# A change to a kernel

A Trainium2 kernel in Tile for eight cores. Each change is traced through the code before it is run; then its result is given, and at the end why.

## The inputs

From the reference program:

~~~python
kernel_name = 'mk_cond_resid_d2_seqx_r4_6558fc'
~~~

The reference program's inputs, by name, type and shape, before any split over the cores:

~~~text
x: bfloat16 [2, 1024, 256]
cond_256: bfloat16 [2, 64]
L0_cond_q_right: bfloat16 [4, 64]
L0_cond_spectral_gate: bfloat16 [1, 1, 1, 64]
L1_cond_Wq: bfloat16 [256, 256]
L1_cond_Wk: bfloat16 [256, 256]
L1_cond_Wv: bfloat16 [256, 256]
L1_cond_Wo: bfloat16 [256, 256]
L1_cond_g1w: bfloat16 [256, 64]
L1_cond_g1b: bfloat16 [256]
L1_cond_b1w: bfloat16 [256, 64]
L1_cond_b1b: bfloat16 [256]
L1_cond_g2w: bfloat16 [256, 64]
L1_cond_g2b: bfloat16 [256]
L1_cond_b2w: bfloat16 [256, 64]
L1_cond_b2b: bfloat16 [256]
L1_cond_gate_w: bfloat16 [1024, 256]
L1_cond_hid_w: bfloat16 [1024, 256]
L1_cond_out_w: bfloat16 [256, 1024]
~~~

## The kernel

This version passes the check below. Lines that stand in the diff are not repeated here, as marked.

~~~python
# ... lines 1 to 3 stand in the diff
from concourse import mybir
from concourse.libnrt import PhysicalAddress
from concourse.replica_groups import get_dma_mask_from_physical, logical_to_physical_core_id
BF = mybir.dt.bfloat16
F32 = mybir.dt.float32
I32 = mybir.dt.int32
ACT = mybir.ActivationFunctionType
OP = mybir.AluOpType
AX = mybir.AxisListType
# ... lines 13 to 21 stand in the diff
    rx = np.zeros((4, 4, 4), np.float32)
    rx[0] = np.eye(4)
    rx[1] = [[0, -1, 0, 0], [1, 0, 0, 0], [0, 0, 0, 1], [0, 0, -1, 0]]
    rx[2] = [[0, 0, -1, 0], [0, 0, 0, -1], [1, 0, 0, 0], [0, 1, 0, 0]]
    rx[3] = [[0, 0, 0, -1], [0, 0, 1, 0], [0, -1, 0, 0], [1, 0, 0, 0]]
    rx[1:] *= -1.0
    tab = np.zeros((128, C_END), np.float32)
    tab[:, C_ID:C_ID + 128] = np.eye(128)
    eye = np.eye(4)
    for p in range(128):
        jj = p // 64
        tab[p, C_DG + p % 64] = 1.0
# ... lines 34 to 40 stand in the diff
        s[1, 0:16] = ls.reshape(16)
# ... lines 42 to 58 stand in the diff
        cp = es.enter_context(tc.tile_pool(name="cp", bufs=1))
        wk = es.enter_context(tc.tile_pool(name="wk", bufs=2))
        pp = es.enter_context(tc.tile_pool(name="pp", bufs=4))
        ps = es.enter_context(tc.tile_pool(name="ps", bufs=2, space=bass.MemoryType.PSUM))
        po = es.enter_context(tc.tile_pool(name="po", bufs=1, space=bass.MemoryType.PSUM))
        pm = es.enter_context(tc.tile_pool(name="pm", bufs=2, space=bass.MemoryType.PSUM))
        ct = lambda shape, dt, name: cp.tile(shape, dt, name=name)
# ... lines 66 to 139 stand in the diff
        A = ct([128, 2, 256], BF, "A")
        A2 = ct([128, 2, 256], BF, "A2")
        dg = tab[:, C_DG:C_DG + 64].rearrange("p (o c) -> p o c", o=1).broadcast_to([128, 4, 64])
# ... lines 143 to 428 stand in the diff
                    v.tensor_copy(PT[:], t16)
# ... lines 430 to 445 stand in the diff
                             in_=land[:, 1:8].rearrange("p r q d -> p (r q) d"))
            else:
                pa = PhysicalAddress.from_phys(root, node_id=arm.node_id_4)
                mask = get_dma_mask_from_physical(arm.pa.phys, root)
                cc.remote_dma(land[:, r], res[:], remote_sem=recv, pid=pa.pnc, routing_id=pa.rid,
                              dma_engine_mask=mask)
~~~

## The check

Each version is built for the chip and then run in the instruction-level simulator with its race detector on. The run must end, and the outputs must be finite and agree with the reference within bounds. A version can fail by a data race, a semaphore race, a deadlock, NaN or inf, wrong values, a read of memory that it has not written, or a refusal by the build. The simulator fills memory that was never written with NaN and refuses most reads of bytes that still belong to an earlier tile. Tile gives a tile its slot at its first write; tiles of one tag take their slots in the order in which the code first writes them, while other ready work may be reordered; a deadlock over slots is found when the kernel is built. The race detector takes semaphore waits and drains, with what follows from them, as order. Queue order serves between TensorE's matmuls and transposes, except in the row-tile case below; on another engine it does not order a compute instruction's write after an earlier compute instruction's read, whatever the distance. It also counts as data races, when nothing orders them, two engines on one PSUM bank and 32-partition quadrant, reads included; two matmuls from different row tiles of one tiling mode into one bank and quadrant; and two Pool instructions in which different Q7 cores both read or both write the same 16 partitions, the cores being counted from each operand's start partition. A wait on an engine's compute instruction covers its earlier compute instructions. Most reads of SBUF or PSUM bytes last written under another tensor's name are refused, padding included.

## Change 1, to the kernel above

~~~diff
--- before.py
+++ after.py
@@ -1,3 +1,4 @@
+import ml_dtypes
 import numpy as np
 from contextlib import ExitStack
 import concourse.bass as bass
@@ -13,9 +14,15 @@
 ET = mybir.EngineType
 D_LO, D_HI = 1e-20, 1e30
 def input_shard_spec():
-    return {"x": ("core_a", ("core_b", "hbm"), None)}
-C_ID, C_DG, C_EYE, C_MSK, C_SEL = 0, 128, 192, 200, 202
-N_SEL = 33
+    own = ("core_b", "hbm")
+    return {
+        "x": ("core_a", own, None),
+        "L1_cond_gate_w": (own, None),
+        "L1_cond_hid_w": (own, None),
+        "L1_cond_out_w": (None, own),
+    }
+C_ID, C_DG, C_EYE, C_MSK, C_SEL = 0, 128, 192, 200, 208
+N_SEL = 32
 C_END = C_SEL + 2 * N_SEL
 def _const_table():
     ls = np.array([[0, -1, -1, -1], [1, 0, -1, 1], [1, 1, 0, -1], [1, -1, 1, 0]], np.float32)
@@ -34,7 +41,7 @@
         for i in range(4):
             for jt in range(2):
                 tab[p, C_EYE + i * 2 + jt] = eye[i, 2 * jt + jj]
-        tab[p, C_MSK + (p // 16) % 2] = 0.25
+        tab[p, C_MSK + p // 16] = 0.25
     for jj in range(2):
         s = tab[:, C_SEL + jj * N_SEL:]
         s[0, 0:16] = eye.reshape(16)
@@ -42,17 +49,15 @@
         for i in range(4):
             for jt in range(2):
                 s[2 + i, 16 + jt * 4:20 + jt * 4] = rx[i].T[2 * jt + jj]
-        s[6, 24] = 1.0
-        s[0, 25] = s[1, 26] = 1.0
+        s[0, 24] = s[1, 25] = 1.0
         for i in range(4):
-            s[2 + i, 29 + i] = 1.0
+            s[2 + i, 28 + i] = 1.0
     return tab
 def kernel(tc, ins, outs):
     nc = tc.nc
     x = ins["x"].rearrange("b t d -> (b t) d")
     out = outs[0].rearrange("b t d -> (b t) d")
     W = lambda n: ins["L1_cond_" + n]
-    import ml_dtypes
     table = nc.inline_tensor(_const_table().astype(ml_dtypes.bfloat16), name="const_table")
     pe, a, v, g, sp = nc.tensor, nc.scalar, nc.vector, nc.gpsimd, nc.sync
     with ExitStack() as es:
@@ -66,74 +71,93 @@
         wt_ = lambda shape, dt, name: wk.tile(shape, dt, tag=name, name=name)
         def pmt(name="pmt"):
             return pm.tile([128, 512], F32, tag="m", name=name)
+        def pst(name="S"):
+            return ps.tile([128, 1024], F32, tag="S", name=name)
         land = ct([128, 8, 2, 256], BF, "land")
         KR = ct([128, 3, 512], BF, "KR")
         VR = ct([128, 3, 544], BF, "VR")
+        FR = ct([128, 3, 1536], BF, "FR")
         cc = es.enter_context(tc.collective(replica_groups=[list(range(8))],
-                                            shared_outs=[land[:], KR[:], VR[:]], sems=2))
-        kvsem, recv = cc.sems
-        qn = ct([7, 64], BF, "qn")
+                                            shared_outs=[land[:], KR[:], VR[:], FR[:]], sems=3))
+        kvsem, fsem, recv = cc.sems
+        main = tc.manual_schedule(engines={ET.PE, ET.Activation, ET.DVE, ET.Pool, ET.SP})
+        main.__enter__()
+        qn = ct([6, 64], BF, "qn")
+        gt = ct([1, 64], BF, "gt")
         tab = ct([128, C_END], BF, "tab")
         xs = ct([128, 2, 256], BF, "xs")
         gw = ct([128, 4, 2, 64], BF, "gw")
         gb = ct([128, 4, 2], BF, "gb")
         tb = ct([128, 64], BF, "tb")
-        wn = {n: ct([128, 2, 256], BF, n) for n in ["Wq", "Wk", "Wv", "Wo"]}
-        wn["gate_w"] = ct([128, 8, 256], BF, "gate_w")
-        wn["hid_w"] = ct([128, 8, 256], BF, "hid_w")
-        wn["out_w"] = ct([128, 2, 1024], BF, "out_w")
+        wn = {n: ct([128, 2, 256], BF, n) for n in ["Wq", "Wk", "Wv", "Wo", "gate_w", "hid_w", "out_w"]}
         qp = lambda n: W(n).rearrange("(q p) d -> p q d", p=128)
+        qb = lambda n: W(n).rearrange("(q p) -> p q", p=128)
+        sp.dma_start(out=tab[:], in_=table[:, :])
+        a.dma_start(out=qn[0:2], in_=ins["cond_256"][:, :])
         sp.dma_start(out=qn[2:6], in_=ins["L0_cond_q_right"][:, :])
-        a.dma_start(out=qn[0:2], in_=ins["cond_256"][:, :])
-        a.dma_start(out=qn[6:7], in_=ins["L0_cond_spectral_gate"].rearrange("a b c d -> (a b c) d"))
-        sp.dma_start(out=tab[:], in_=table[:, :])
+        a.dma_start(out=gt[:], in_=ins["L0_cond_spectral_gate"].rearrange("a b c d -> (a b c) d"))
         sp.dma_start(out=xs[:], in_=x.rearrange("(q p) d -> p q d", p=128))
+        for i, n in enumerate(["g1", "b1"]):
+            g.dma_start(out=gw[:, i], in_=qp(n + "w"))
         a.dma_start(out=wn["Wq"][:], in_=qp("Wq"))
         a.dma_start(out=wn["Wk"][:], in_=qp("Wk"))
-        a.preload_act_table_set("natural_log_exp_and_others")
+        a.dma_start(out=wn["Wv"][:], in_=qp("Wv"))
         bat = sp.snap(sp.partition_id() // 4)
         sp.dma_start(out=tb[:], in_=ins["cond_256"][bass.ds(bat, 1), :].partition_broadcast(128))
-        sp.dma_start(out=wn["Wv"][:], in_=qp("Wv"))
-        for i, n in enumerate(["g1", "b1", "g2", "b2"]):
-            g.dma_start(out=gw[:, i], in_=qp(n + "w"))
-            g.dma_start(out=gb[:, i], in_=W(n + "b").rearrange("(q p) -> p q", p=128))
-        for n in ["Wo", "gate_w", "hid_w", "out_w"]:
+        for i, n in enumerate(["g1", "b1"]):
+            sp.dma_start(out=gb[:, i], in_=qb(n + "b"))
+        a.preload_act_table_set("exp_and_others")
+        for n in ["gate_w", "hid_w", "out_w", "Wo"]:
             sp.dma_start(out=wn[n][:], in_=qp(n))
+        for i, n in ((2, "g2"), (3, "b2")):
+            sp.dma_start(out=gw[:, i], in_=qp(n + "w"))
+            sp.dma_start(out=gb[:, i], in_=qb(n + "b"))
         ident = tab[:, C_ID:C_ID + 128]
-        epsq = ct([128, 1], F32, "epsq")
-        epsn = ct([128, 1], F32, "epsn")
+        jk = ct([128, 512], BF, "jk")
         ones = ct([128, 1], BF, "ones")
         VA = ct([128, 544], BF, "VA")
         VAv = VA[:].rearrange("p (k h d) -> p k h d", k=2, h=16)
-        v.memset(epsq[:], 1e-8)
-        v.memset(epsn[:], 1e-6)
+        v.memset(jk[:], 0.0)
         v.memset(ones[:], 1.0)
-        mhalf = ct([128, 1], F32, "mhalf")
+        mhalf = ct([128, 2], F32, "mhalf")
         v.memset(mhalf[:], -0.5)
         v.memset(VAv[:, :, :, 16:17], 1.0)
+        def rsqrt(dst, src, eps):
+            g.tensor_scalar(src, src, eps, None, OP.add)
+            g.tensor_tensor(dst, src, mhalf[:, 0:dst.shape[1]], OP.pow)
+        oA = po.tile([128, 512], F32, tag="O0", name="oA")
+        oB = po.tile([128, 512], F32, tag="O1", name="oB")
+        def warm(k, n=512):
+            for _ in range(k):
+                pe.matmul(oA[:, 0:n], jk[:, 0:128], jk[:, 0:n], start=True, stop=True)
+        warm(6)
         tq = pmt("tq")
         for jj in range(2):
-            pe.matmul(tq[64 * jj:64 * jj + 64, 0:N_SEL], qn[:], tab[0:7, C_SEL + jj * N_SEL:C_SEL + (jj + 1) * N_SEL],
+            r = slice(64 * jj, 64 * jj + 64)
+            pe.matmul(tq[r, 0:N_SEL], qn[:], tab[0:6, C_SEL + jj * N_SEL:C_SEL + (jj + 1) * N_SEL],
                       start=True, stop=True)
+        tg = pmt("tg")
+        for jj in range(2):
+            r = slice(64 * jj, 64 * jj + 64)
+            pe.matmul(tg[r, 0:1], gt[:], ones[0:1, :], start=True, stop=True)
         qs = ct([128, N_SEL], F32, "qs")
         v.tensor_copy(qs[:], tq[:, 0:N_SEL])
         sq = ct([128, 2, 4], F32, "sq")
-        q8 = qs[:, 25:33].rearrange("p (a b) -> p a b", a=2)
+        q8 = qs[:, 24:32].rearrange("p (a b) -> p a b", a=2)
         v.tensor_mul(sq[:], q8, q8)
         nn = ct([128, 2], F32, "nn")
-        v.tensor_reduce(nn[:], sq[:], AX.X, OP.add)
-        lnn = ct([128, 2], F32, "lnn")
-        lns = ct([128, 1], F32, "lns")
-        rs = ct([128, 1], F32, "rs")
-        a.activation(lnn[:], nn[:], ACT.Ln, bias=epsq[:], accum_out=lns[:])
-        a.activation(rs[:], lns[:], ACT.Exp, scale=-0.5)
         prod = ct([128, 4, 2, 4], F32, "prod")
         Lb = qs[:, 0:16].rearrange("p (i o k) -> p i o k", i=4, o=1).broadcast_to([128, 4, 2, 4])
         Rb = qs[:, 16:24].rearrange("p (o j k) -> p o j k", o=1, j=2).broadcast_to([128, 4, 2, 4])
+        M8 = ct([128, 8], F32, "M8")
+        rn = ct([128, 2], F32, "rn")
+        rs = ct([128, 1], F32, "rs")
         v.tensor_tensor(prod[:], Lb, Rb, OP.mult)
-        M8 = ct([128, 8], F32, "M8")
+        v.tensor_reduce(nn[:], sq[:], AX.X, OP.add)
+        rsqrt(rn[:], nn[:], 1e-8)
         v.tensor_reduce(M8[:].rearrange("p (i j) -> p i j", i=4), prod[:], AX.X, OP.add)
-        v.tensor_scalar(M8[:], M8[:], qs[:, 24:25], None, OP.mult)
+        v.tensor_scalar(M8[:], M8[:], tg[:, 0:1], None, OP.mult)
+        v.tensor_mul(rs[:], rn[:, 0:1], rn[:, 1:2])
         M = ct([128, 4, 2], BF, "M")
         v.scalar_tensor_tensor(M[:].rearrange("p i j -> p (i j)"), M8[:], rs[:], tab[:, C_EYE:C_EYE + 8],
                                OP.mult, OP.add)
@@ -143,286 +167,342 @@
         for jt in range(2):
             v.tensor_tensor(A[:, jt].rearrange("p (i c) -> p i c", i=4), dg,
                             M[:, :, jt:jt + 1].broadcast_to([128, 4, 64]), OP.mult)
-        g.tensor_scalar(A2[:], A[:], 2.0, None, OP.mult)
-        gains = []
-        for s in range(2):
+        gains, gprods = [], []
+        def gain_products(s):
             gp = ct([128, 4, 64], F32, f"gprod{s}")
             g.tensor_tensor(gp[:], gw[:, 2 * s:2 * s + 2].rearrange("p a q d -> p (a q) d"),
                             tb[:].rearrange("p (o d) -> p o d", o=1).broadcast_to([128, 4, 64]), OP.mult)
+            gprods.append(gp)
+        def gain_sums(s):
             gs = ct([128, 4], F32, f"gs{s}")
-            v.tensor_reduce(gs[:], gp[:], AX.X, OP.add)
+            v.tensor_reduce(gs[:], gprods[s][:], AX.X, OP.add)
             v.tensor_tensor(gs[:], gs[:], gb[:, 2 * s:2 * s + 2].rearrange("p a q -> p (a q)"), OP.add)
             gains.append(gs)
-        def transpose4(src, dst, copy):
-            t = pmt()
-            t16 = t[:].bitcast(BF)
+        gain_products(0)
+        def transpose4(src, t16):
             for i in range(2):
                 for q in range(2):
                     pe.transpose(t16[:, i * 256 + q * 128:i * 256 + q * 128 + 128],
                                  src[:, q, i * 128:(i + 1) * 128], ident)
-            copy(dst[:].rearrange("p a b -> p (a b)"), t16[:, 0:512])
+        flat = lambda t: t.rearrange("p a b -> p (a b)")
         xT = ct([128, 2, 256], BF, "xT")
         wt = {n: ct([128, 2, 256], BF, n + "T") for n in ["Wq", "Wk", "Wv", "Wo"]}
-        transpose4(xs, xT, a.copy)
-        transpose4(wn["Wq"], wt["Wq"], a.copy)
-        transpose4(wn["Wk"], wt["Wk"], a.copy)
-        def rms(src, name):
+        FW = ct([128, 3, 512], BF, "FW")
+        t = pmt("txT")[:].bitcast(BF)
+        transpose4(xs, t)
+        a.copy(flat(xT[:]), t[:, 0:512])
+        tw = pst("tw")
+        tq16, tk16 = tw[:, 0:512].bitcast(BF), tw[:, 512:1024].bitcast(BF)
+        transpose4(wn["Wq"], tq16)
+        transpose4(wn["Wk"], tk16)
+        KT = ct([128, 2, 256], BF, "KT")
+        Qs = ct([128, 2, 2, 128], BF, "Qs")
+        QP = ct([128, 2, 2, 8, 128], BF, "QP")
+        xn = ct([128, 2, 256], BF, "xn")
+        x1 = pst("x1")
+        x1q = [x1[:, q * 512:q * 512 + 256] for q in range(2)]
+        tsl = [slice(q * 128, (q + 1) * 128) for q in range(2)]
+        for q in range(2):
+            for i in range(2):
+                pe.matmul(x1q[q], xT[:, i, tsl[q]], A[:, i, :], start=i == 0, stop=i == 1)
+        tv16 = pmt("tv")[:].bitcast(BF)
+        transpose4(wn["Wv"], tv16)
+        inv1, z1 = [], []
+        for q in range(2):
             junk = wt_([128, 256], BF, "junk")
             ss = wt_([128, 1], F32, "ss")
-            ln = wt_([128, 1], F32, "ln")
+            a.activation(junk[:], x1q[q], ACT.Square, scale=1.0 / 16, accum_out=ss[:])
             inv = wt_([128, 1], F32, "inv")
-            a.activation(junk[:], src, ACT.Square, accum_out=ss[:])
-            a.activation(ln[:], ss[:], ACT.Ln, scale=1.0 / 256, bias=epsn[:])
-            a.activation(inv[:], ln[:], ACT.Exp, scale=-0.5)
-            return inv
-        KT = ct([128, 2, 256], BF, "KT")
-        QP = ct([128, 2, 2, 256], BF, "QP")
-        xn = ct([128, 2, 256], BF, "xn")
-        x1 = ps.tile([128, 1024], F32, tag="S", name="x1")
+            rsqrt(inv[:], ss[:], 1e-6)
+            inv1.append(inv)
+        v.tensor_copy(flat(wt["Wq"][:]), tq16[:, 0:512])
+        v.tensor_copy(flat(wt["Wk"][:]), tk16[:, 0:512])
+        a.copy(flat(wt["Wv"][:]), tv16[:, 0:512])
         for q in range(2):
+            z = wt_([128, 256], BF, "z")
+            v.tensor_scalar(z[:], x1q[q], inv1[q][:], None, OP.mult)
+            z1.append(z)
+            if q == 0:
+                gain_sums(0)
+        qk = [oA, oB]
+        def own_norm(q):
+            t16 = pmt()[:].bitcast(BF)
             for i in range(2):
-                pe.matmul(x1[:, q * 512:q * 512 + 256], xT[:, i, q * 128:(q + 1) * 128], A[:, i, :],
-                          start=i == 0, stop=i == 1)
-        transpose4(wn["Wv"], wt["Wv"], v.tensor_copy)
-        for q in range(2):
-            qs_ = slice(q * 128, (q + 1) * 128)
-            inv = rms(x1[:, q * 512:q * 512 + 256], "n1")
-            z = wt_([128, 256], BF, "z")
-            v.tensor_scalar(z[:], x1[:, q * 512:q * 512 + 256], inv[:], None, OP.mult)
-            t = pmt()
-            t16 = t[:].bitcast(BF)
+                pe.transpose(t16[:, i * 128:(i + 1) * 128], z1[q][:, i * 128:(i + 1) * 128], ident)
             for i in range(2):
-                pe.transpose(t16[:, i * 128:(i + 1) * 128], z[:, i * 128:(i + 1) * 128], ident)
+                v.tensor_scalar(xn[:, i, tsl[q]], t16[:, i * 128:(i + 1) * 128], gains[0][:, i:i + 1],
+                                gains[0][:, 2 + i:3 + i], OP.mult, OP.add)
+        def own_qk(q):
+            for n, o in (("Wq", 0), ("Wk", 256)):
+                for c in range(2):
+                    for i in range(2):
+                        pe.matmul(qk[q][:, o + c * 128:o + (c + 1) * 128], wt[n][:, i, c * 128:(c + 1) * 128],
+                                  xn[:, i, tsl[q]], start=i == 0, stop=i == 1)
+            a.copy(Qs[:, q], qk[q][:, 0:256].rearrange("p (c l) -> p c l", c=2))
+            a.copy(KT[:, :, tsl[q]], qk[q][:, 256:512].rearrange("p (c m) -> p c m", c=2))
+        def q_masks(lt, c):
+            for h in range(8):
+                v.tensor_scalar(QP[:, lt, c, h], Qs[:, lt, c], tab[:, C_MSK + h:C_MSK + h + 1], None, OP.mult)
+        vt = {}
+        def own_v(q):
+            t = vt[q] = pmt()
             for i in range(2):
-                v.tensor_scalar(xn[:, i, qs_], t16[:, i * 128:(i + 1) * 128], gains[0][:, i:i + 1],
-                                gains[0][:, 2 + i:3 + i], OP.mult, OP.add)
-            t = pmt()
-            for c in range(2):
-                for i in range(2):
-                    pe.matmul(t[:, c * 128:(c + 1) * 128], wt["Wq"][:, i, c * 128:(c + 1) * 128], xn[:, i, qs_],
-                              start=i == 0, stop=i == 1)
-            tv = t[:, 0:256].rearrange("p (c l) -> p c l", c=2)
-            v.tensor_scalar(QP[:, :, 0, qs_], tv, tab[:, C_MSK:C_MSK + 1], None, OP.mult)
-            v.tensor_scalar(QP[:, :, 1, qs_], tv, tab[:, C_MSK + 1:C_MSK + 2], None, OP.mult)
-            t = pmt()
-            for c in range(2):
-                for i in range(2):
-                    pe.matmul(t[:, c * 128:(c + 1) * 128], wt["Wk"][:, i, c * 128:(c + 1) * 128], xn[:, i, qs_],
-                              start=i == 0, stop=i == 1)
-            v.tensor_copy(KT[:, :, qs_], t[:, 0:256].rearrange("p (c m) -> p c m", c=2))
-            t = pmt()
-            for i in range(2):
-                pe.matmul(t[:, 0:256], xn[:, i, qs_], wt["Wv"][:, i], start=i == 0, stop=i == 1)
-            v.tensor_copy(VAv[:, q, :, 0:16], t[:, 0:256].rearrange("p (h d) -> p h d", h=16))
-        a.preload_act_table_set("exp_and_others")
-        for arm in tc.SwitchCoreId([ET.Pool], n=512):
-            r = arm.logical % 8
-            for s in range(1, 4):
-                d = r // 4 * 4 + (r + s) % 4
-                dst = logical_to_physical_core_id((arm.logical - r + d) % 128, arm.node_id_4, trn_type="TRN2")
-                pa = PhysicalAddress.from_phys(dst, node_id=arm.node_id_4)
-                mask = get_dma_mask_from_physical(arm.pa.phys, dst)
-                slot = (4 - s) % 4 - 1
-                for lnd, src in ((KR, KT[:].rearrange("p c m -> p (c m)")), (VR, VA[:])):
-                    cc.remote_dma(lnd[:, slot], src, remote_sem=kvsem, pid=pa.pnc, routing_id=pa.rid,
-                                  dma_engine_mask=mask)
-        cc.wait_inc(kvsem, 6 * 16, acquire=[KR[:], VR[:]])
-        def keys(slot, r, c, kt):
+                pe.matmul(t[:, 0:256], xn[:, i, tsl[q]], wt["Wv"][:, i], start=i == 0, stop=i == 1)
+        def own_v_out(q):
+            v.tensor_copy(VAv[:, q, :, 0:16], vt[q][:, 0:256].rearrange("p (h d) -> p h d", h=16))
+        def keys(slot, c, kt):
             if slot == 0:
-                return KT[r:r + 32, c, kt * 128:(kt + 1) * 128]
-            return KR[r:r + 32, slot - 1, c * 256 + kt * 128:c * 256 + kt * 128 + 128]
+                return KT[:, c, kt * 128:(kt + 1) * 128]
+            return KR[:, slot - 1, c * 256 + kt * 128:c * 256 + kt * 128 + 128]
         def vals(slot, kt, h):
             if slot == 0:
                 return VAv[:, kt, h, :]
             return VR[:, slot - 1, kt * 272 + h * 17:kt * 272 + h * 17 + 17]
-        O = [po.tile([128, 512], F32, name=f"O{lt}") for lt in range(2)]
-        tiles = [(0, lt, c, rp) for lt in range(2) for c in range(2) for rp in range(2)]
-        tiles += [(s, lt, c, rp) for lt in range(2) for s in range(1, 4) for c in range(2) for rp in range(2)]
-        last = {lt: max(i for i, t in enumerate(tiles) if t[1] == lt) for lt in range(2)}
-        first = {lt: min(i for i, t in enumerate(tiles) if t[1] == lt) for lt in range(2)}
-        St, Pt = {}, {}
+        def fw(n, s):
+            j = ("gate_w", "hid_w", "out_w").index(n)
+            return (FW[:, j] if s == 0 else FR[:, s - 1, j * 512:(j + 1) * 512]).rearrange("p (i m) -> p i m", i=2)
+        tiles = [(0, kt, lt, c) for lt in range(2) for c in range(2) for kt in range(2)]
+        tiles += [(s, kt, lt, c) for lt in range(2) for s in range(1, 4) for kt in range(2) for c in range(2)]
+        n = len(tiles)
+        last = {lt: max(i for i, t in enumerate(tiles) if t[2] == lt) for lt in range(2)}
+        first = {lt: min(i for i, t in enumerate(tiles) if t[2] == lt) for lt in range(2)}
+        St, Pt, O = {}, {}, {}
         def scores(i):
-            s, lt, c, rp = tiles[i]
-            S = St[i] = ps.tile([128, 1024], F32, tag="S", name="S")
-            for kt in range(2):
-                for rr in range(2):
-                    r = 32 * (2 * rp + rr)
-                    pe.matmul(S[:, rr * 512 + kt * 256:rr * 512 + kt * 256 + 256], keys(s, r, c, kt),
-                              QP[r:r + 32, c, :, lt * 128:(lt + 1) * 128], start=True, stop=True)
+            s, kt, lt, c = tiles[i]
+            S = St[i] = pst()
+            for hf in range(2):
+                pe.matmul(S[:, hf * 512:(hf + 1) * 512], keys(s, c, kt),
+                          QP[:, lt, c, hf * 4:hf * 4 + 4].rearrange("p h l -> p (h l)"), start=True, stop=True)
         def probs(i):
             P = Pt[i] = pp.tile([128, 1024], BF, tag="P", name="P")
             a.activation(P[:], St.pop(i)[:], ACT.Exp)
         def weighted(i):
-            s, lt, c, rp = tiles[i]
+            s, kt, lt, c = tiles[i]
             P = Pt.pop(i)
-            for rr in range(2):
-                for kt in range(2):
-                    for par in range(2):
-                        h = c * 8 + rp * 4 + rr * 2 + par
-                        o = rr * 512 + kt * 256 + par * 128
-                        pe.matmul(O[lt][:, h * 17:(h + 1) * 17], P[:, o:o + 128], vals(s, kt, h),
-                                  start=(i == first[lt] and rr == kt == par == 0),
-                                  stop=(i == last[lt] and rr == kt == par == 1))
-        for n in ["gate_w", "hid_w"]:
-            wt[n] = ct([128, 2, 1024], BF, n + "T")
-        wt["out_w"] = ct([128, 8, 256], BF, "out_wT")
-        def fill_in(n, i, hf):
-            t = pmt()
-            t16 = t[:].bitcast(BF)
-            for q in range(4):
-                pe.transpose(t16[:, q * 128:(q + 1) * 128], wn[n][:, hf * 4 + q, i * 128:(i + 1) * 128], ident)
-            v.tensor_copy(wt[n][:, i, hf * 512:hf * 512 + 512], t16[:, 0:512])
-        def fill_out(k):
-            t = pmt()
-            t16 = t[:].bitcast(BF)
-            for kk in range(2):
-                for q in range(2):
-                    pe.transpose(t16[:, kk * 256 + q * 128:kk * 256 + q * 128 + 128],
-                                 wn["out_w"][:, q, (k + kk) * 128:(k + kk + 1) * 128], ident)
-            v.tensor_scalar(wt["out_w"][:, k:k + 2].rearrange("p k e -> p (k e)"), t16[:, 0:512], 0.5, None, OP.mult)
-        slots = {i: [] for i in range(64)}
-        fl = [lambda: transpose4(wn["Wo"], wt["Wo"], v.tensor_copy)]
-        fl += [lambda n=n, i=i, hf=hf: fill_in(n, i, hf) for n in ["gate_w", "hid_w"] for i in range(2) for hf in range(2)]
-        fl += [lambda k=k: fill_out(k) for k in range(0, 8, 2)]
-        for i, f in enumerate(fl):
-            slots[3 + i].append(f)
+            if lt not in O:
+                O[lt] = po.tile([128, 512], F32, tag=f"O{lt}", name=f"O{lt}")
+            for hh in range(8):
+                h = c * 8 + hh
+                pe.matmul(O[lt][:, h * 17:(h + 1) * 17], P[:, hh * 128:(hh + 1) * 128], vals(s, kt, h),
+                          start=(i == first[lt] and hh == 0), stop=(i == last[lt] and hh == 7))
+        def ffn_weight(j, nm):
+            t16 = pmt()[:].bitcast(BF)
+            transpose4(wn[nm], t16)
+            v.tensor_copy(FW[:, j], t16[:, 0:512])
+        def wo_weight():
+            t16 = pmt()[:].bitcast(BF)
+            transpose4(wn["Wo"], t16)
+            v.tensor_copy(flat(wt["Wo"][:]), t16[:, 0:512])
+        def arms(engines):
+            for arm in tc.SwitchCoreId(engines, n=512):
+                r = arm.logical % 8
+                yield arm, r, lambda d: logical_to_physical_core_id(
+                    (arm.logical - r + d) % 128, arm.node_id_4, trn_type="TRN2")
+        def send_to_batch(pairs, sem):
+            for arm, r, phys in arms([ET.Pool]):
+                for s in range(1, 4):
+                    dst = phys(r // 4 * 4 + (r + s) % 4)
+                    pa = PhysicalAddress.from_phys(dst, node_id=arm.node_id_4)
+                    mask = get_dma_mask_from_physical(arm.pa.phys, dst)
+                    for src, land_ in pairs:
+                        cc.remote_dma(land_[:, 3 - s], src, remote_sem=sem, pid=pa.pnc, routing_id=pa.rid,
+                                      dma_engine_mask=mask)
         OT = ct([128, 2, 256], BF, "OT")
         xn2 = ct([128, 2, 256], BF, "xn2")
         act = ct([128, 8, 256], BF, "act")
         res = ct([128, 2, 256], BF, "res")
         okt = ct([128, 2, 16], BF, "okt")
-        def tail(lt, guard=True, late=False):
-            ls = slice(lt * 128, (lt + 1) * 128)
-            st = {}
-            Ov = O[lt][:, 0:272].rearrange("p (h d) -> p h d", h=16)
-            def s_norm():
-                rec = wt_([128, 16, 1], F32, "rec")
+        class Tail:
+            def __init__(self, lt, late, silu, hpool=True):
+                self.lt, self.late, self.silu, self.hpool = lt, late, silu, hpool
+                self.ls = slice(lt * 128, (lt + 1) * 128)
+                self.hv = {}
+            def Ov(self, c):
+                return O[self.lt][:, c * 136:(c + 1) * 136].rearrange("p (h d) -> p h d", h=8)
+            def norm(self, c):
+                Ov = self.Ov(c)
+                rec = wt_([128, 8, 1], F32, "rec")
                 v.reciprocal(rec[:], Ov[:, :, 16:17])
-                On = st["On"] = wt_([128, 256], BF, "On")
-                v.tensor_tensor(On[:].rearrange("p (h d) -> p h d", h=16), Ov[:, :, 0:16],
-                                rec[:].broadcast_to([128, 16, 16]), OP.mult)
-            def s_tr():
-                t = pmt()
-                t16 = t[:].bitcast(BF)
+                On = self.On = wt_([128, 128], BF, "On")
+                v.tensor_tensor(On[:].rearrange("p (h d) -> p h d", h=8), Ov[:, :, 0:16],
+                                rec[:].broadcast_to([128, 8, 16]), OP.mult)
+            def check(self, c):
+                Ov = self.Ov(c)
+                ok = wt_([128, 8, 1], F32, "ok")
+                v.tensor_scalar(ok[:], Ov[:, :, 16:17], D_LO, None, OP.is_ge)
+                v.scalar_tensor_tensor(okt[:, self.lt, c * 8:c * 8 + 8].rearrange("p (h o) -> p h o", o=1),
+                                       Ov[:, :, 16:17], D_HI, ok[:], OP.is_le, OP.mult)
+            def tr(self, c):
+                t16 = pmt()[:].bitcast(BF)
+                pe.transpose(t16[:, 0:128], self.On[:], ident)
+                v.tensor_copy(OT[:, c, self.ls], t16[:, 0:128])
+            def h0(self):
+                self.h = po.tile([128, 512], F32, tag="O0", name="h") if self.late and self.hpool else pmt()
                 for i in range(2):
-                    pe.transpose(t16[:, i * 128:(i + 1) * 128], st["On"][:, i * 128:(i + 1) * 128], ident)
-                v.tensor_copy(OT[:, :, ls], t16[:, 0:256].rearrange("p (i l) -> p i l", i=2))
-                if guard:
-                    ok = wt_([128, 16, 1], F32, "ok")
-                    v.tensor_scalar(ok[:], Ov[:, :, 16:17], D_LO, None, OP.is_ge)
-                    v.scalar_tensor_tensor(okt[:, lt].rearrange("p (h o) -> p h o", o=1), Ov[:, :, 16:17], D_HI, ok[:],
-                                           OP.is_le, OP.mult)
-            def s_h0():
-                h = st["h"] = pmt()
-                for i in range(2):
-                    pe.matmul(h[:, 0:256], xT[:, i, ls], A[:, i], start=i == 0, stop=False)
-            def s_h1():
-                for i in range(2):
-                    pe.matmul(st["h"][:, 0:256], OT[:, i, ls], wt["Wo"][:, i], start=False, stop=i == 1)
-            def s_rms():
+                    pe.matmul(self.h[:, 0:256], xT[:, i, self.ls], A[:, i], start=i == 0, stop=False)
+            def h1(self, i):
+                pe.matmul(self.h[:, 0:256], OT[:, i, self.ls], wt["Wo"][:, i], start=False, stop=i == 1)
+            def rms(self):
                 junk = wt_([128, 256], BF, "junk")
                 ss = wt_([128, 1], F32, "ss")
-                inv = st["inv"] = wt_([128, 1], F32, "inv")
-                a.activation(junk[:], st["h"][:, 0:256], ACT.Square, accum_out=ss[:])
-                v.tensor_scalar(ss[:], ss[:], 1.0 / 256, 1e-6, OP.mult, OP.add)
-                g.tensor_tensor(inv[:], ss[:], mhalf[:], OP.pow)
-            def s_z():
-                z = st["z"] = wt_([128, 256], BF, "z")
-                v.tensor_scalar(z[:], st["h"][:, 0:256], st["inv"][:], None, OP.mult)
-            def s_xn():
+                self.inv = wt_([128, 1], F32, "inv")
+                a.activation(junk[:], self.h[:, 0:256], ACT.Square, scale=1.0 / 16, accum_out=ss[:])
+                rsqrt(self.inv[:], ss[:], 1e-6)
+                self.hb = wt_([128, 256], BF, "hb")
+                v.tensor_copy(self.hb[:], self.h[:, 0:256])
+            def diag(self):
+                self.dg = wt_([128, 128], BF, "dgi")
+                v.tensor_scalar(self.dg[:], ident, self.inv[:], None, OP.mult)
+            def xn(self):
                 t = pmt()
-                t16 = t[:].bitcast(BF)
                 for i in range(2):
-                    pe.transpose(t16[:, i * 128:(i + 1) * 128], st["z"][:, i * 128:(i + 1) * 128], ident)
+                    pe.matmul(t[:, i * 128:(i + 1) * 128], self.hb[:, i * 128:(i + 1) * 128], self.dg[:],
+                              start=True, stop=True)
                 for i in range(2):
-                    v.tensor_scalar(xn2[:, i, ls], t16[:, i * 128:(i + 1) * 128], gains[1][:, i:i + 1],
+                    v.tensor_scalar(xn2[:, i, self.ls], t[:, i * 128:(i + 1) * 128], gains[1][:, i:i + 1],
                                     gains[1][:, 2 + i:3 + i], OP.mult, OP.add)
-            def s_proj(n, hf):
-                if late:
-                    if n == "gate_w":
-                        st["GH"] = ps.tile([128, 1024], F32, tag="S", name="GH")
-                    t = st["GH"][:, 0:512] if n == "gate_w" else st["GH"][:, 512:1024]
+            def proj(self, nm, hf):
+                if self.late:
+                    if nm == "gate_w":
+                        self.GH = pst("GH")
+                    t = self.GH[:, 0:512] if nm == "gate_w" else self.GH[:, 512:1024]
                 else:
                     t = pmt()[:]
-                st[n] = t
+                self.hv[nm, hf] = t
                 for k in range(4):
-                    kk = hf * 4 + k
+                    w = fw(nm, hf * 2 + k // 2)
                     for i in range(2):
-                        pe.matmul(t[:, k * 128:(k + 1) * 128], wt[n][:, i, kk * 128:(kk + 1) * 128], xn2[:, i, ls],
-                                  start=i == 0, stop=i == 1)
-            def s_exp():
-                e = st["e"] = wt_([128, 512], F32, "e")
-                a.activation(e[:], st["gate_w"], ACT.Tanh, scale=0.5)
-            def s_act(hf):
+                        pe.matmul(t[:, k * 128:(k + 1) * 128], w[:, i, (k % 2) * 128:(k % 2) * 128 + 128],
+                                  xn2[:, i, self.ls], start=i == 0, stop=i == 1)
+            def nonlin(self, hf):
+                e = self.e = wt_([128, 512], F32, "e")
+                if self.silu:
+                    a.activation(e[:], self.hv["gate_w", hf], ACT.Silu)
+                else:
+                    a.activation(e[:], self.hv["gate_w", hf], ACT.Tanh, scale=0.5)
+            def gate(self, hf):
+                k4 = lambda t: t.rearrange("p (k l) -> p k l", k=4)
+                dst = act[:, hf * 4:hf * 4 + 4, self.ls]
+                if self.silu:
+                    v.tensor_tensor(dst, k4(self.e[:]), k4(self.hv["hid_w", hf]), OP.mult)
+                    return
                 s = wt_([128, 512], F32, "sil")
-                v.scalar_tensor_tensor(s[:], st["e"][:], 1.0, st["gate_w"], OP.add, OP.mult)
-                v.tensor_tensor(act[:, hf * 4:hf * 4 + 4, ls], s[:].rearrange("p (k l) -> p k l", k=4),
-                                st["hid_w"].rearrange("p (k l) -> p k l", k=4), OP.mult)
-            def s_y0():
-                y = st["y"] = pmt()
+                v.scalar_tensor_tensor(s[:], self.e[:], 1.0, self.hv["gate_w", hf], OP.add, OP.mult)
+                v.scalar_tensor_tensor(act[:, hf * 4:hf * 4 + 4, self.ls], k4(s[:]), 0.5, k4(self.hv["hid_w", hf]),
+                                       OP.mult, OP.mult)
+            def y0(self):
+                self.y = pmt()
                 for i in range(2):
-                    pe.matmul(y[:, 0:256], xT[:, i, ls], A2[:, i], start=i == 0, stop=False)
-                    pe.matmul(y[:, 0:256], OT[:, i, ls], wt["Wo"][:, i], start=False, stop=False)
-            def s_y1(hf):
+                    pe.matmul(self.y[:, 0:256], xT[:, i, self.ls], A2[:, i], start=i == 0, stop=False)
+                    pe.matmul(self.y[:, 0:256], OT[:, i, self.ls], wt["Wo"][:, i], start=False, stop=False)
+            def y1(self, hf):
                 for k in range(hf * 4, hf * 4 + 4):
-                    pe.matmul(st["y"][:, 0:256], act[:, k, ls], wt["out_w"][:, k], start=False, stop=k == 7)
-            def s_res():
-                v.tensor_copy(res[:, lt], st["y"][:, 0:256])
-            return (s_norm, s_tr, s_h0, s_h1, s_rms, s_z, s_xn, s_proj, s_exp, s_act, s_y0, s_y1, s_res)
-        def run_late(fs, h0_done=False):
-            s_norm, s_tr, s_h0, s_h1, s_rms, s_z, s_xn, s_proj, s_exp, s_act, s_y0, s_y1, s_res = fs
-            if not h0_done:
-                s_h0()
-            s_norm(); s_tr(); s_h1(); s_rms(); s_z(); s_xn()
-            s_proj("gate_w", 0); s_exp(); s_proj("hid_w", 0); s_act(0)
-            s_y0()
-            s_proj("gate_w", 1); s_exp(); s_proj("hid_w", 1); s_act(1)
-            s_y1(0); s_y1(1); s_res()
-        s_norm, s_tr, s_h0, s_h1, s_rms, s_z, s_xn, s_proj, s_exp, s_act, s_y0, s_y1, s_res = tail(0)
-        b = last[0] + 1
-        plan = [[s_norm], [s_tr], [s_h0, s_h1], [s_rms], [s_z], [s_xn], [lambda: s_proj("gate_w", 0)],
-                [lambda: s_proj("hid_w", 0), s_exp], [lambda: s_act(0), lambda: s_proj("gate_w", 1)],
-                [lambda: s_proj("hid_w", 1), s_exp], [lambda: s_act(1), s_y0, lambda: s_y1(0)],
-                [lambda: s_y1(1), s_res]]
-        for i, f in enumerate(plan):
-            slots[b + i] += f
-        tb1 = tail(1, late=True)
-        slots[last[1]].append(tb1[2])
-        n = len(tiles)
-        with tc.manual_schedule(engines={ET.PE, ET.Activation, ET.DVE}):
-            scores(0)
-            scores(1)
-            for i in range(n):
-                probs(i)
-                if i + 2 < n:
-                    scores(i + 2)
-                weighted(i)
-                for f in slots[i]:
-                    f()
-            run_late(tb1, h0_done=True)
-            fl = pmt()
-            pe.matmul(fl[0:1, 0:32], ones[:], okt[:].rearrange("p a h -> p (a h)"), start=True, stop=True)
-            cnt = ct([1, 1], F32, "cnt")
-            v.tensor_reduce(cnt[:], fl[0:1, 0:32], AX.X, OP.add)
-            cnti = ct([1, 1], I32, "cnti")
-            v.tensor_copy(cnti[:], cnt[:])
+                    pe.matmul(self.y[:, 0:256], act[:, k, self.ls], fw("out_w", k // 2)[:, k % 2],
+                              start=False, stop=k == 7)
+            def out(self):
+                v.tensor_copy(res[:, self.lt], self.y[:, 0:256])
+            def ffn(self):
+                self.proj("gate_w", 0)
+                self.nonlin(0)
+                self.proj("hid_w", 0)
+                self.gate(0)
+                self.proj("gate_w", 1)
+                self.nonlin(1)
+                self.proj("hid_w", 1)
+                self.gate(1)
+                self.y0()
+                self.y1(0)
+                self.y1(1)
+                self.out()
+        TA, TB = Tail(0, False, False), Tail(1, True, True)
+        slots = {i: [] for i in range(n)}
+        def at(i, *fs):
+            slots[i] += fs
+        at(1, lambda: q_masks(1, 0))
+        at(3, lambda: q_masks(1, 1))
+        at(4, lambda: ffn_weight(0, "gate_w"))
+        at(5, lambda: ffn_weight(1, "hid_w"))
+        at(6, lambda: ffn_weight(2, "out_w"))
+        at(7, wo_weight, lambda: gain_sums(1))
+        b = last[0]
+        at(b, lambda: TA.norm(0))
+        at(b + 1, lambda: TA.tr(0), lambda: TA.norm(1), lambda: TA.check(0))
+        at(b + 2, lambda: TA.tr(1), TA.h0, lambda: TA.h1(0), lambda: TA.check(1))
+        at(b + 3, lambda: TA.h1(1))
+        at(b + 4, TA.rms)
+        at(b + 5, TA.diag)
+        at(b + 6, TA.xn)
+        at(b + 7, lambda: TA.proj("gate_w", 0))
+        at(b + 8, lambda: TA.proj("hid_w", 0), lambda: TA.nonlin(0))
+        at(b + 9, lambda: TA.gate(0), lambda: TA.proj("gate_w", 1))
+        at(b + 10, lambda: TA.proj("hid_w", 1), lambda: TA.nonlin(1))
+        at(b + 11, lambda: TA.gate(1), TA.y0, lambda: TA.y1(0))
+        at(n - 2, TB.h0)
+        own_norm(0)
+        own_qk(0)
+        own_norm(1)
+        own_qk(1)
+        q_masks(0, 0)
+        scores(0)
+        scores(1)
+        own_v(0)
+        own_v(1)
+        q_masks(0, 1)
+        own_v_out(0)
+        own_v_out(1)
+        for i in range(n):
+            probs(i)
+            if i + 2 < n:
+                scores(i + 2)
+            weighted(i)
+            for f in slots[i]:
+                f()
+            if i == 0:
+                send_to_batch(((KT[:].rearrange("p c m -> p (c m)"), KR), (VA[:], VR)), kvsem)
+                cc.wait_inc(kvsem, 6 * 16, acquire=[KR[:], VR[:]])
+                g.tensor_scalar(A2[:], A[:], 2.0, None, OP.mult)
+                gain_products(1)
+            if i == 8:
+                send_to_batch(((FW[:].rearrange("p j m -> p (j m)"), FR),), fsem)
+                cc.wait_inc(fsem, 3 * 16, acquire=[FR[:]])
+        a.preload_act_table_set("silu_and_others")
+        TB.norm(0)
+        TB.tr(0)
+        TB.norm(1)
+        TB.tr(1)
+        TB.h1(0)
+        TB.h1(1)
+        TB.rms()
+        TA.y1(1)
+        TA.out()
+        TB.check(0)
+        TB.check(1)
+        TB.diag()
+        TB.xn()
+        fl = pmt()
+        pe.matmul(fl[0:1, 0:32], ones[:], okt[:].rearrange("p a h -> p (a h)"), start=True, stop=True)
+        cnt = ct([1, 1], F32, "cnt")
+        cnti = ct([1, 1], I32, "cnti")
+        v.tensor_reduce(cnt[:], fl[0:1, 0:32], AX.X, OP.add)
+        v.tensor_copy(cnti[:], cnt[:])
+        TB.ffn()
+        main.__exit__(None, None, None)
         good = nc.values_load(cnti[0:1, 0:1], min_val=0, max_val=4096)
         with tc.If(good < 4096):
             for lt in range(2):
+                O[lt] = po.tile([128, 512], F32, tag=f"O{lt}", name=f"Of{lt}")
                 for h in range(16):
-                    c, r, par = h // 8, 32 * (h % 8 // 2), h % 2
-                    S = ps.tile([128, 1024], F32, tag="S", name="S")
+                    c, hh = h // 8, h % 8
+                    S = pst()
                     for s in range(4):
-                        mv = KT[r:r + 32, c, :] if s == 0 else KR[r:r + 32, s - 1, c * 256:c * 256 + 256]
-                        pe.matmul(S[:, s * 256:(s + 1) * 256], QP[r:r + 32, c, par, lt * 128:(lt + 1) * 128], mv,
-                                  start=True, stop=True)
+                        mv = KT[:, c, :] if s == 0 else KR[:, s - 1, c * 256:c * 256 + 256]
+                        pe.matmul(S[:, s * 256:(s + 1) * 256], QP[:, lt, c, hh], mv, start=True, stop=True)
                     mx = wt_([128, 1], F32, "mx")
                     v.tensor_reduce(mx[:], S[:], AX.X, OP.max)
                     v.tensor_scalar(mx[:], mx[:], -1.0, None, OP.mult)
                     P = pp.tile([128, 1024], BF, tag="P", name="P")
                     a.activation(P[:], S[:], ACT.Exp, bias=mx[:])
-                    t = pmt()
-                    t16 = t[:].bitcast(BF)
+                    t16 = pmt()[:].bitcast(BF)
                     for k in range(8):
                         pe.transpose(t16[:, k * 128:(k + 1) * 128], P[:, k * 128:(k + 1) * 128], ident)
                     PT = pp.tile([128, 1024], BF, tag="P", name="PT")
@@ -430,16 +510,23 @@
                     for k in range(8):
                         pe.matmul(O[lt][:, h * 17:(h + 1) * 17], PT[:, k * 128:(k + 1) * 128], vals(k // 2, k % 2, h),
                                   start=(h == 0 and k == 0), stop=(h == 15 and k == 7))
-                run_late(tail(lt, guard=False, late=True))
-        for arm in tc.SwitchCoreId([ET.Pool, ET.SP], n=512):
-            r = arm.logical % 8
-            root = logical_to_physical_core_id((arm.logical - r) % 128, arm.node_id_4, trn_type="TRN2")
+                T = Tail(lt, True, True, hpool=False)
+                T.norm(0)
+                T.tr(0)
+                T.norm(1)
+                T.tr(1)
+                T.h0()
+                T.h1(0)
+                T.h1(1)
+                T.rms()
+                T.diag()
+                T.xn()
+                T.ffn()
+        for arm, r, phys in arms([ET.Pool, ET.SP]):
+            root = phys(0)
             if r == 0:
                 cc.wait_entry_barrier(synchronizes=[land[:]])
-                nrecv = 0
-                for s in range(1, 8):
-                    src = logical_to_physical_core_id((arm.logical + s) % 128, arm.node_id_4, trn_type="TRN2")
-                    nrecv += get_dma_mask_from_physical(src, root).bit_count()
+                nrecv = sum(get_dma_mask_from_physical(phys(s), root).bit_count() for s in range(1, 8))
                 cc.wait_inc(recv, nrecv, acquire=[land[:]])
                 sp.dma_start(out=out[0:256, :].rearrange("(q p) d -> p q d", p=128), in_=res[:])
                 sp.dma_start(out=out[256:2048, :].rearrange("(r q p) d -> p (r q) d", p=128, q=2),
~~~

### Trace

1. Hunks in order.
- Import moved to the top; `input_shard_spec` shards gate, hid and out weights by `own`. `C_SEL` becomes 208, `N_SEL` 32, with 8 mask columns.
- The gate row moves from `qn` to `gt`; `FR`, `fsem` and a full-engine manual schedule are added.
- Loads are reordered; `jk`, `rsqrt` on Pool, `oA`/`oB` (tags O0, O1) and `tg` are added.
- The `x1`/Q/K/V prologue is rewritten, and `QP` holds 8 masked copies per `c`.
- The tiles now run per (s, kt, lt, c). FFN weights are transposed locally and sent. The `Tail` class uses tag O0 for `h`, with Silu for the second half.
- The fallback and the final arms are adapted.

2. Table columns. ID is 0..127, DG 128..191, EYE 192..199, MSK 200..207 since `p // 16` reaches 7, and SEL 208..271, so `C_END` = 272. Selector columns 24, 25 and 28..31 are set, while 26 and 27 stay zero. `q8 = qs[:, 24:32]` as 2×4 gives the two cond components plus zeros, then the four right components. `qn[:]` has K=6 against `tab[0:6]`. These agree.

3. Gate scalar. `pe.matmul(tg[r, 0:1], gt[:], ones[0:1, :]...)` has K=1, M=64, and gives `gt[0, p % 64]` on all 128 partitions, as the old column 24 did. `tensor_scalar(M8, M8, tg[:, 0:1])` has one SBUF tensor and a PSUM pointer scalar. The Trainium skill's PSUM page does not count pointer scalars toward the one PSUM tensor input. Legal. `ones` is memset before it.

4. Does `rsqrt` touch PSUM from Pool? Its operands are `nn`, `rn`, `ss`, `inv` and `mhalf`, all SBUF. Shapes are [128,2] with `mhalf[:, 0:2]`, then [128,1]. Square with scale 1/16 sums x²/256, then adds 1e-6 and takes the power -0.5. `rs` is the product of the two inverse roots, which equals the old exp of the summed logs.

5. PSUM space: `ps` 2×2 banks, `po` O0 and O1, `pm` 2, for 8 in all.
Slots, prologue: `tq` is freed by the `qs` copy and `tg` by the `M8` scaling, both coded before `txT` and `tv` need them. `tw` and `x1` take the two S slots. `scores(0)` and `scores(1)` need the Wq/Wk copies and the `z` writes, which come earlier in DVE order. `oA` is written by `warm`, then by `own_qk(0)`, and freed by the two ACT copies. `O[0]` is first written in `weighted(0)`, later in code. `oB` goes the same way before `O[1]`. `jk` is memset before `warm` reads it.

6. Accumulation. `own_qk` runs four groups in one bank, each finished before the next `start`. A later start clears bits, not data, so finished sums stay. `weighted(0)` starts only at hh=0, clearing the whole bank; heads 8..15 at i=2 find clear bits and overwrite. `first` is 0 and 4, and `last` is 19 and 31, with n=32. `stop` is harmless.

7. Scores order. Tiles: i=0 (kt0,c0), 1 (kt1,c0), 2 (kt0,c1), 3 (kt1,c1) for lt 0, then 4..7 for lt 1, 8..19 remote lt 0, 20..31 remote lt 1. `scores(0)`, `scores(1)` need `QP[:,0,0]`, written before. `scores(2)` is at i=0, after `q_masks(0, 1)`. `scores(4)` at i=2 follows `at(1)`; `scores(6)` at i=4 follows `at(3)`. K=128 against a Q that is zero outside the head's 16 partitions gives that head's dot product with 0.25. S is [keys, 4×128] per bank, and P's block `hh*128` is the right lhsT.

8. Exchange. `land_[:, 3 - s]`: a receiver d hears from d−s, which is its neighbour 4−s, stored at index 3−s; `keys(slot)` reads slot−1. For FR there are three senders at 16 each, so `3 * 16`. KT and VA are complete before i=0, as `own_v_out` precedes the loop and the ones columns are memset. FW is filled at slots 4, 5, 6 and sent at i=8. `scores(8)` is issued at i=6, after the kv wait traced at i=0. FR is first read at b+7=26, after the wait traced at i=8.

9. Can the Pool waits close a cycle? Pool sends before it waits. `gain_products(1)` and `A2` follow the kv wait; DVE's `gain_sums(1)` at slot 7 needs the former. FW's DVE copies at 4..6 come before that. PE meets `scores(8)` before the `out_w` transposes, but that needs only peers' kv sends, each made at i=0. The Pool `rsqrt` of TA at slot 23 follows the `fsem` wait, which needs only peers' i=8 sends. No cycle appears.

10. FFN meaning. gate/hid shards are [256,256] rows of hidden units, and out is [256,256] with hidden columns. The transposes give d on partitions for gate and hid, hidden on partitions for out. `proj` uses s = hf*2+k//2 and half k%2, stored at act index hf*4+k; `y1` uses `fw("out_w", k // 2)[:, k % 2]`. The hidden order is permuted per core, but alike in all three, and the sum ignores it. The old 0.5 in out_w is now in `gate` for tanh, and Silu needs none.

11. Tail slots. b=19, so slots run to 30. Slot 30: `TA.gate(1)` frees both pm tiles, `y0` takes one, then `TB.h0` takes tag O0. O[0]'s last readers are `TA.check(1)` and norm at slots 20..21, earlier. Is `TA.y` held too long? It lives from slot 30 to `TA.out()`, across `TB.tr(0)` and `TB.tr(1)`, each needing a pm slot. Strict alternation would give `tr(1)` the slot of `y`, whose release needs `TA.y1(1)` behind it on PE: a cycle. Slots, though, come from those free at first write, and `tr(0)`'s is freed by its OT copy. So `tr(1)` reuses it. After `TA.out` both are free for `TB.xn`, `fl` and `y`.

12. `Tail.xn`: lhsT `hb`, rhs diagonal of `inv` gives [d, l] scaled; F32 result in two finished groups. `hv` and `e` are consumed before being replaced: `gate(0)` at slot 28 precedes `nonlin(1)` at 29. `GH` puts gate and hid in separate banks, so ACT and PE stay apart; two S slots suffice. wk tags have two buffers, and at most two live tiles each (`inv1`, `z1`). Each STT or TT has at most one PSUM tensor.

13. Tables: exp_and_others has exp and tanh. Silu is a listed function; the Trainium skill does not name the set `silu_and_others`, which leaves a small build risk. TA's Tanh calls precede that preload.

14. Fallback: O tags are new tiles after h is released; `hpool=False` puts h in pm. S is [l, 4×256], and PT block k maps to (k//2, k%2). `okt` has both halves written before `fl`, and the full count is 128×32 = 4096.

15. No fault was found. The riskiest new access is PE's read of FR in `fw` at slot 26; `cc.wait_inc(fsem, 3 * 16, acquire=[FR[:]])` closes it. Remaining doubt lies in the `tr(1)` slot beside `TA.y`, and in the builder's acceptance of the core switch inside the manual schedule. The forecast is a pass.

Verdict before the run: it passes the check (chance of passing: 77 in 100).

### Result

The version passed the check.

## Why change 1 passed

A near version deadlocked:

~~~text
concourse.bass_interp.DeadlockException: Deadlock detected!
Tile pmt_5499 (needed by I-5500, InstMatmult from kernel.py::328) is waiting for a slot of tag 'm' of pool 'pm' (bufs=2); all of that tag's slots are held by pmt_5472, pmt_5481.
If the tiles on a line above must be live at the same time, raise bufs= for their tag or give some of them another tag.
Core 0, ins I-5501, InstTensorCopy from kernel.py::329 deadlocked waiting for instruction I-5500, InstMatmult from kernel.py::328 to complete in instruction I-5501
Core 0, ins I-5503, InstReciprocal from kernel.py::316 deadlocked waiting for instruction I-5501, InstTensorCopy from kernel.py::329 to start in instruction I-5503
[cut]
~~~

From that version to this one (the hunks that bear on the fault; 8 others are left out):

~~~diff
--- before.py
+++ after.py
@@ -305,6 +314,6 @@
         okt = ct([128, 2, 16], BF, "okt")
         class Tail:
-            def __init__(self, lt, late, silu, guard=True):
-                self.lt, self.late, self.silu, self.guard = lt, late, silu, guard
+            def __init__(self, lt, late, silu, hpool=True):
+                self.lt, self.late, self.silu, self.hpool = lt, late, silu, hpool
                 self.ls = slice(lt * 128, (lt + 1) * 128)
                 self.hv = {}
@@ -329,5 +338,5 @@
                 v.tensor_copy(OT[:, c, self.ls], t16[:, 0:128])
             def h0(self):
-                self.h = pmt()
+                self.h = po.tile([128, 512], F32, tag="O0", name="h") if self.late and self.hpool else pmt()
                 for i in range(2):
                     pe.matmul(self.h[:, 0:256], xT[:, i, self.ls], A[:, i], start=i == 0, stop=False)
~~~

The tightest place is tag `m`, which has two slots. At slot 30 `TA.y0` takes one and keeps it until `TA.out()`, coded after `TB.tr(0)`, `TB.tr(1)` and `TB.rms()`. `TB.h0` opens its accumulator in the same slot 30. Here it uses `po.tile([128, 512], F32, tag="O0", name="h") if self.late and self.hpool else pmt()`. `O[0]`'s last reader is `TA.check(1)` at slot 21, so O0 can be reused, and one `m` slot stays free for TB's transposes.

In the near version `h0` was `self.h = pmt()`. Its message names a matmult waiting for tag `m`, a tensor copy behind it and a reciprocal behind that. This matches `TB.tr(0)`, its copy to `OT` and `TB.norm(1)`. The two holders are likely `TA.y` and `TB.h`; the message does not name them so. `y` is released only after `TA.y1(1)`, and `h` only after `h1` and `rms`, all behind the blocked transpose.

The rule is in the message: tiles that must be live at the same time, and are more than their tag's slots, need more `bufs` or other tags. The near version never became a program.

On a chip. No chip run of this version is shown, and a pass in the simulator leaves that open.

The trace in hindsight. Step 11 decided it: it saw `TB.h0` take O0 and `y` span both transposes. It did not say that `h` in `m` would fill the tag. It worried over "Strict alternation" at `tr(1)`, while the near run blocked, by its copy and reciprocal, at what is likely `tr(0)`.

Step 9 is false in "Pool sends before it waits", in "`gain_products(1)` and `A2` follow the kv wait", and in the `rsqrt` that "follows the `fsem` wait": `cc.wait_inc` by default only declares the count and holds no engine; uses of the acquired buffers wait. No cycle still holds.

The pass settles the `tr(1)` slot, the core switch inside the manual schedule, and step 13's guess about `silu_and_others`, as far as the build and simulator go.

To carry over. When a change interleaves two tails over a two-slot PSUM tag, list every tile of the tag still open at each new tile's first write, and if they fill its slots, check that the release of at least one is not coded behind that write.
